# A change to a kernel

A Trainium2 kernel in raw Bass. Each change is traced through the code before it is run; then its result is given, and at the end why.

## The inputs

From the reference program:

~~~python
kernel_name = 'mk_xattn_ffn_d1_seqx_r8_8a40aa'
~~~

The reference program's inputs, by name, type and shape:

~~~text
x: float32 [4, 256, 128]
ctx_768: float32 [4, 256, 96]
L0_xattn_q_w: float32 [128, 128]
L0_xattn_q_b: float32 [128]
L0_xattn_kv_w: float32 [96, 256]
L0_xattn_kv_b: float32 [256]
L0_xattn_proj_w: float32 [128, 128]
L0_xattn_proj_b: float32 [128]
L0_ffn_ln1_w: float32 [128]
L0_ffn_ln2_w: float32 [128]
L0_ffn_Wq: float32 [128, 128]
L0_ffn_bq: float32 [128]
L0_ffn_Wk: float32 [128, 32]
L0_ffn_bk: float32 [32]
L0_ffn_Wv: float32 [128, 32]
L0_ffn_bv: float32 [32]
L0_ffn_qn_w: float32 [8]
L0_ffn_kn_w: float32 [8]
L0_ffn_Wg: float32 [8, 8]
L0_ffn_bg: float32 [8]
L0_ffn_Wo: float32 [128, 128]
L0_ffn_bo: float32 [128]
L0_ffn_Wr: float32 [128, 8]
L0_ffn_br: float32 [8]
L0_ffn_W1: float32 [8, 128, 512]
L0_ffn_b1: float32 [8, 512]
L0_ffn_W2: float32 [8, 256, 128]
L0_ffn_b2: float32 [8, 128]
~~~

## The kernel

This version passes the check below. Parts that the changes do not touch are left out, as marked.

~~~python
import numpy as np
import concourse.bass as bass
from concourse import mybir
from contextlib import ExitStack
B, T, C = 4, 256, 128
CD = 96
H, HD = 16, 8
G = 4
E, HID = 8, 256
P = 128
TT = T // P
NT = B * TT
QKV = C + 2 * G * HD
NPART = 3
ROWS = NPART * NPART * HD
SROWS = ROWS + 2
KROWS = 96
RING = 3
WRING = 3
PRING = 4
HALF = H // 2
BEATS = H // 4 * TT
SCALE = HD ** -0.5
NEWTON = 3
ET = NT + E - 1
SKIP = 1 << 20
W1_B = 2 * HID
W1C = W1_B + 2 * HID // P
C_QB, C_KB, C_LN1, C_LN2, C_QN, C_KN, C_BG, C_P, C_VB = 0, 1, 2, 3, 4, 5, 6, 7, 8
NCOL = C_VB + 1
N_I, N_IP, N_BEF = 0, P, 2 * P
NNUM = N_BEF + E * E
R_PB, R_BQKV, R_BO, R_BR = 0, C, C + QKV, 2 * C + QKV
NROW = R_BR + E
def transformer(nc, x, ctxT, cols, rows, wq, wk, wv, wp, wqkv, wg, wo, wr, w1, w2, b2, ident, tri, rope,
          revs, numbers, ones_row, q_rows, k_rows, k2_rows, h_rows, out):
    i32 = mybir.dt.int32
    fp32, bf16 = mybir.dt.float32, mybir.dt.bfloat16
    ALU, ACT, AX = mybir.AluOpType, mybir.ActivationFunctionType, mybir.AxisListType
    ctx = ExitStack()
    with ctx:
        def sb(name, shape, dt=fp32):
            return ctx.enter_context(nc.sbuf_tensor(name, shape, dt))
        def ps(name, cols):
            return ctx.enter_context(nc.psum_tensor(name, [P, cols], fp32))
        def sem(name):
            return ctx.enter_context(nc.semaphore(name))
        X = sb("X", [P, NT, C])
        CT = sb("CT", [CD, B * T])
        COL = sb("COL", [P, NCOL])
        ROW = sb("ROW", [P, NROW])
        WQ, WK, WV = sb("WQ", [C, C]), sb("WK", [CD, C]), sb("WV", [CD, C])
        WP, WQKV = sb("WP", [C, C]), sb("WQKV", [C, QKV])
        WG, WO, WR = sb("WG", [C, C]), sb("WO", [C, C]), sb("WR", [C, E])
        W1 = sb("W1", [C, E, W1C])
        W2 = sb("W2", [P, E, 2, C])
        BF = sb("BF", [E, C])
        BPT = sb("BPT", [E, NPART, C], bf16)
        BROW = sb("BROW", [KROWS, E * C], bf16)
        ID = sb("ID", [P, P])
        IDB = sb("IDB", [P, P], bf16)
        TRI = sb("TRI", [P, P])
        TRIB = sb("TRIB", [P, 4, P], bf16)
        ROPE = sb("ROPE", [P, TT, 2, HD])
        REV = sb("REV", [P, E])
        NEGHALF = sb("NEGHALF", [P, 64])
        QBS = sb("QBS", [P, 1])
        QNS = sb("QNS", [P, 1])
        BGH = sb("BGH", [P, 1])
        NUM = sb("NUM", [P, NNUM])
        BEFB = sb("BEFB", [P, P], bf16)
        PARTB = sb("PARTB", [P, P], bf16)
        ONEB = sb("ONEB", [P, P], bf16)
        XB = sb("XB", [P, NT, C])
        X1 = sb("X1", [P, NT, C])
        Z = sb("Z", [P, TT, C])
        VBT = sb("VBT", [C, P])
        PBV = sb("PBV", [P, C])
        ZB = sb("ZB", [P, NT, C])
        HR = sb("HR", [P, NT, 2, C])
        MV1 = sb("MV1", [P, NT, 2])
        ST = sb("ST", [P, NT, 6])
        SM1 = sb("SM1", [P, NT])
        XN = sb("XN", [P, NT, C])
        XNT = [sb(f"XNT{i}", [C, T]) for i in range(2)]
        QKF = [sb(f"QKF{i}", [P, 2, T]) for i in range(2)]
        R1 = [sb(f"R1{i}", [P, 2, T]) for i in range(2)]
        PT = [sb(f"PT{i}", [P, NPART, 2, T], bf16) for i in range(2)]
        QA = [sb(f"QA{i}", [P, H, T], bf16) for i in range(RING)]
        KA = [sb(f"KA{i}", [P, H, T], bf16) for i in range(RING)]
        VA = [sb(f"VA{i}", [P, TT, H, 32]) for i in range(B)]
        VB = [sb(f"VB{i}", [P, TT, G, 32]) for i in range(B)]
        NEGM = sb("NEGM", [P, TT, H])
        MHL = sb("MHL", [P, 2, 2, HALF, TT], bf16)
        MTS = sb("MTS", [2 * TT * HALF, 2, P], bf16)
        EX = [sb(f"EX{i}", [P, 4 * T]) for i in range(PRING)]
        OS = sb("OS", [P, 2 * T])
        RC = sb("RC", [P, 16, 2])
        ON = sb("ON", [P, 16, 16])
        ONT = sb("ONT", [C, T])
# ... lines 101 to 103 left out
        HT = sb("HT", [C, T])
        QKVS = sb("QKVS", [P, TT, QKV])
        NH2 = H + G
        SQ = sb("SQ", [P, TT, NH2 * HD])
        SSQ = sb("SSQ", [P, TT * NH2])
        RQ = sb("RQ", [P, TT * NH2])
        RT = sb("RT", [P, TT * NH2])
        ROT = sb("ROT", [P, TT, HD, NH2])
        ROTS = sb("ROTS", [P, TT, HD, NH2])
        QN = sb("QN", [P, TT, NH2 * HD])
        TH = sb("TH", [C, T])
        GT = sb("GT", [C, T])
        XP = sb("XP", [P, TT, C])
        SS3 = sb("SS3", [P, 4, TT])
        XPT = sb("XPT", [C, T])
        LG = sb("LG", [P, TT, E])
        MXL = sb("MXL", [P, 2, TT])
        EQ = sb("EQ", [P, TT, E])
        OH = sb("OH", [P, NT, E], bf16)
        CNT = sb("CNT", [P, E])
        OVER = sb("OVER", [P, E, NT])
        TILES = sb("TILES", [P, E])
        BEFT = sb("BEFT", [P, E, E])
        FIRST = sb("FIRST", [P, E])
        AFTER = sb("AFTER", [P, ET, E - 1])
        EJ = sb("EJ", [P, ET])
        EJI = sb("EJI", [1, ET], i32)
        PICK = sb("PICK", [P, 2, NT, E])
        RANK = sb("RANK", [P, 2, NT])
        PAST = sb("PAST", [P, NT, NT - 1])
        SLOT = sb("SLOT", [P, 2, NT])
        INROW = sb("INROW", [P, NT, P], bf16)
        INTILE = sb("INTILE", [P, NT, 3, ET], bf16)
        IDS = sb("IDS", [P, 3, ET])
        IDF = sb("IDF", [P, 2, ET])
        IDX = sb("IDX", [P, 2, ET], mybir.dt.uint32)
        GR = KA[(2 * B - 1) % RING][:, :, :].rearrange("p h t -> p (h t)").bitcast(fp32).rearrange("p (n c) -> p n c", n=NT)
        HJ = [sb(f"HJ{i}", [C, P]) for i in range(2)]
        WJ = [KA[(2 * B - 2) % RING][:, :, :].rearrange("p h t -> p (h t)").bitcast(fp32)[:, W1C * i:W1C * i + W1C]
              for i in range(WRING)]
        SJ = [sb(f"SJ{i}", [P, HID]) for i in range(2)]
        AJ = [sb(f"AJ{i}", [P, HID]) for i in range(2)]
        WARM = sb("WARM", [P, 1])
        S = [ps(f"S{i}", 1024) for i in range(2)]
        MXX = ps("MXX", 1024)
        MX = [MXX[:, 512 * i:512 * i + 512] for i in range(2)]
        O = ps("O", 512)
        MS = ps("MS", 512)
        MSB = MS[:, :].bitcast(bf16)
        U = [S[0][:, 512 * i:512 * i + 512] for i in range(2)]
        TRJ = S[1][:, 0:P]
        Y = O[:, 0:C]
        ld = {k: sem(f"ld_{k}") for k in ("x0", "x1", "ctx0", "ctx", "cols", "rows", "id", "wq", "wk", "wv", "wp", "wqkv",
                                          "tri", "rope", "wg", "wo", "wr", "w1", "w2", "b2", "rev", "num", "pad")}
        cst = sem("constants_ready")
        route_cst = sem("route_cst")
# ... lines 160 to 166 left out
        pool_step = sem("pool_step")
        scores = sem("scores")
        probs = sem("probs")
        masked = sem("masked")
# ... lines 171 to 175 left out
        mts = sem("mts")
        m_rows = [[sem(f"m_rows{i}_{half}") for half in range(2)] for i in range(RING)]
        mv1 = sem("mv1")
        rstd1 = sem("rstd1")
        xn = sem("xn")
        xn_t = sem("xn_t")
        xnt = sem("xnt")
        qk_ps = sem("qk_ps")
        v_ps = sem("v_ps")
        va = sem("va")
        vb = sem("vb")
        k0_ps = sem("k0_ps")
        qkf = sem("qkf")
        part1, rest1, part2, part3 = sem("part1"), sem("rest1"), sem("part2"), sem("part3")
        q_out = [sem(f"q_out{c}") for c in range(NPART)]
        k_out = [sem(f"k_out{c}") for c in range(NPART)]
        q_stacked = [sem(f"q_stacked{i}") for i in range(RING)]
        k_stacked = [sem(f"k_stacked{i}") for i in range(RING)]
        o_sb = sem("o_sb")
        o_t = sem("o_t")
        on = sem("on")
# ... lines 197 to 238 left out
        wj = sem("wj")
        u_ps = sem("u_ps")
        sj = sem("sj")
        aj = sem("aj")
        y_ps = sem("y_ps")
        done = sem("done")
        scattered = sem("scattered")
        block = ctx.enter_context(nc.Block())
        NE = 2 * B
        PAUSE = 3
        LAG = 7
        STEP = 4
        AT1 = {"pj": 19.5, "x1": 19.75, "rstd2": 20.75, "hz_t": 21.25, "ht": 21.5, "qkv": 22.25, "qkvs": 22.5,
               "squares": 22.75, "ssq": 24, "newton": 24.25, "qn": 26.25, "qn_t": 26.75, "qkf": 27, "rest1": 27.75,
               "part2": 28.5, "part3": 29, "z": 35}
        AT2 = {"gate": 19.5, "tanh": 19.75, "gt": 20.25, "wo": 20.75, "xp": 21, "ss3": 21.5, "rms3": 21.75,
               "xp_t": 22, "xpt": 22.25, "h2": 23.25, "router": 23.25, "lg": 23.75}
        BOTH = {"o_sb": 17, "o_t": 17.5, "on": 17.75, "on_t": 18.5, "ont": 18.75}
        def start(e):
            return BEATS * e + (PAUSE if e >= B else 0)
        def at(step, now):
            for table, first, n in ((AT1, 0, B), (AT2, B, B), (BOTH, 0, NE)):
                if step in table:
                    for b in range(n):
                        if now == start(b + first) + table[step]:
                            return b
                    return None
        ROUTE = int(start(NE - 1) + AT2["lg"]) + 1
        START = ROUTE + 4
        GATHERS = ROUTE + 3
        LAST = START + ET + 2
        TIMES = [i / STEP for i in range(STEP * LAST)]
        def attention_at(now, behind=0.0):
            for e in range(NE):
                beat = now - behind - start(e) - LAG
                if beat in range(BEATS):
                    return e, int(beat)
            return None
        def banks_at(now):
            for e in range(NE):
                beat = now - start(e)
                if 0 <= beat < BEATS and 2 * beat == int(2 * beat):
                    return e, list(range(int(nbanks(e) * beat / BEATS), int(nbanks(e) * (beat + 0.5) / BEATS)))
            return None, []
        def half_done(now, behind=0.0):
            for e in range(NE):
                for half in range(2):
                    if now - behind == start(e) + BEATS // 2 * (half + 1):
                        return e, half
            return None
        def routing(now, lag=0):
            return now == ROUTE + lag
        def expert_steps(now):
            return [now - START] if START - 1 <= now and now == int(now) else []
        def has_tile(j):
            return 0 <= j < ET
        def rows_of(n, lo, hi):
            if n < NT:
                return GR[:, n, lo:hi]
            j = n - NT
            return EX[j // 4][:, 2 * C * (j % 4) + lo:2 * C * (j % 4) + hi]
        def nbanks(e):
            return 16 if e < B else 12
        def bank_of(e, k):
            if e < B:
                u, q, half = k // 4, k // 2 % 2, k % 2
                return range(4 * u + 2 * half, 4 * u + 2 * half + 2), q, T
            u, w = k // 3, k % 3
            if w == 0:
                return range(4 * u, 4 * u + 4), 0, P
            return range(4 * u + 2 * (w - 1), 4 * u + 2 * w), 1, T
        def banks_before(e):
            return sum(nbanks(i) for i in range(e))
        def ring_uses(e):
            return e // RING + 1
        @block.sync
        def _(sp):
            sp.dma_start(X[:, 0:TT, :], x[:, 0:TT, :]).then_inc(ld["x0"], 16)
            sp.dma_start(CT[:, 0:T], ctxT[:, 0:T]).then_inc(ld["ctx0"], 16)
            sp.dma_start(WK[:, :], wk).then_inc(ld["wk"], 16)
            sp.dma_start(COL[:, :], cols).then_inc(ld["cols"], 16)
            sp.dma_start(X[:, TT:NT, :], x[:, TT:NT, :]).then_inc(ld["x1"], 16)
            sp.dma_start(CT[:, T:B * T], ctxT[:, T:B * T]).then_inc(ld["ctx"], 16)
            sp.dma_start(WV[:, :], wv).then_inc(ld["wv"], 16)
            for i in range(RING):
                sp.dma_start(KA[i][ROWS:SROWS, :, :].rearrange("p h t -> p (h t)").bitcast(fp32),
                             ones_row.broadcast_to([SROWS - ROWS, H * T // 2])).then_inc(ld["pad"], 16)
            def heads_of_k(e):
                return H if e < B else G
            def k_store(e, c):
                nk, k_e = heads_of_k(e), k_rows[e] if e < B else k2_rows[e - B]
                sp.dma_start(k_e[c].rearrange("i p t -> p i t"),
                             PT[e % 2][0:nk * HD, c, 1, None, :].broadcast_to([nk * HD, NPART, T])).then_inc(k_out[c], 16)
            def q_store(e, c):
                sp.dma_start(q_rows[e, c], PT[e % 2][:, c, 0, :]).then_inc(q_out[c], 16)
            def k_load(e, c):
                nk, k_e = heads_of_k(e), k_rows[e] if e < B else k2_rows[e - B]
                sp.wait_ge(k_out[c], 16 * (e + 1))
                sp.dma_start(KA[e % RING][c:ROWS:NPART, 0:nk, :].rearrange("p h t -> p (h t)"),
                             k_e[c].rearrange("i (d h) t -> (i d) (h t)", h=nk)).then_inc(k_stacked[e % RING], 16)
            def q_load(e, c):
                n = NPART * HD
                sp.wait_ge(q_out[c], 16 * (e + 1))
                sp.dma_start(QA[e % RING][n * c:n * c + n, :, :].rearrange("p h t -> p (h t)"),
                             q_rows[e, c].rearrange("(d h) t -> d (h t)", h=H)[:, None, :]
                             .broadcast_to([HD, NPART, H * T])).then_inc(q_stacked[e % RING], 16)
            def stack(e):
                for c, ready in enumerate((part1, part2, part3)):
                    sp.wait_ge(ready, 2 * e + 2)
                    q_store(e, c)
                    k_store(e, c)
                if e >= RING:
                    sp.wait_ge(scores, BEATS * (e - RING + 1))
                for c in range(NPART):
                    q_load(e, c)
                    k_load(e, c)
            def maxima_in(e, half):
                sp.wait_ge(mts, 2 * e + half + 1)
                sp.dma_start(QA[e % RING][ROWS:SROWS, HALF * half:HALF * half + HALF, :]
                             .rearrange("p h (q t) -> p (h q) t", q=TT), MTS[:, half, :]).then_inc(m_rows[e % RING][half], 16)
            def expert_weights(e):
                sp.dma_start(W1[:, e, :], w1[:, e, :]).then_inc(ld["w1"], 16)
                sp.dma_start(W2[:, e, :, :], w2[:, e, :, :]).then_inc(ld["w2"], 16)
            for c, ready in enumerate((part1, part2, part3)):
                sp.wait_ge(ready, 1)
                k_store(0, c)
                if c:
                    k_load(0, c - 1)
                if c == 1:
                    sp.wait_ge(part1, 2)
                    q_store(0, 0)
            sp.wait_ge(part2, 2)
            q_store(0, 1)
            k_load(0, 2)
            q_load(0, 0)
            sp.wait_ge(part3, 2)
            q_store(0, 2)
            q_load(0, 1)
            q_load(0, 2)
            sp.dma_start(TRI[:, :], tri).then_inc(ld["tri"], 16)
            sp.dma_start(WP[:, :], wp).then_inc(ld["wp"], 16)
            stack(1)
            sp.dma_start(WQKV[:, :], wqkv).then_inc(ld["wqkv"], 16)
            sp.dma_start(ROPE[:, :, :, :], rope).then_inc(ld["rope"], 16)
            maxima_in(0, 0)
            stack(2)
            maxima_in(0, 1)
            sp.dma_start(WG[:, :], wg).then_inc(ld["wg"], 16)
            sp.dma_start(WO[:, :], wo).then_inc(ld["wo"], 16)
            sp.dma_start(WR[:, :], wr).then_inc(ld["wr"], 16)
            sp.dma_start(REV[:, :], revs.broadcast_to([P, E])).then_inc(ld["rev"], 16)
            sp.dma_start(BF[:, :], b2).then_inc(ld["b2"], 16)
            sp.dma_start(NUM[:, :], numbers.broadcast_to([P, NNUM])).then_inc(ld["num"], 16)
            expert_weights(0)
            maxima_in(1, 0)
            expert_weights(1)
            maxima_in(1, 1)
            stack(3)
            expert_weights(2)
            maxima_in(2, 0)
            expert_weights(3)
            maxima_in(2, 1)
            expert_weights(4)
            maxima_in(3, 0)
            maxima_in(3, 1)
            for e in range(4, NE):
                stack(e)
                maxima_in(e, 0)
                maxima_in(e, 1)
                if e < NE - 1:
                    expert_weights(e + 1)
            for b in range(B):
                sp.wait_ge(h2, b + 1)
                sp.wait_ge(rr, b + 1)
                sp.dma_start(h_rows[T * b:T * b + T].rearrange("(t p) c -> p t c", p=P),
                             HR[:, TT * b:TT * b + TT, :, :].rearrange("p t a c -> p t (a c)"))\
                    .then_inc(h_stored[b], 16)
            sp.wait_ge(scattered, 16 * ET)
        @block.gpsimd
        def _(pool):
            n = [0]
            def link(ins):
                n[0] += 1
                ins.then_inc(pool_step, 1)
                pool.wait_ge(pool_step, n[0])
            def rsqrt(out_, in_, w, mult, eps):
                link(pool.tensor_scalar(out_, in_, mult, eps, ALU.mult, ALU.add))
                return pool.tensor_tensor(out_, out_, NEGHALF[:, 0:w], ALU.pow)
            link(pool.memset(NEGHALF[:, :], -0.5))
            def zero_values(V_, nh):
                link(pool.memset(V_[:, :, :, :], 0.0))
                v = V_[:, :, :, :].rearrange("p k (r s j) c -> p (k r) s j c", s=2, j=nh // 4)
                for s in range(2):
                    pool.memset(v[:, :, s, :, 16 + s:17 + s], 1.0).then_inc(va_zero, 1)
            def ln1_rstd(lo, hi):
                pool.wait_ge(mv1, hi // TT)
                rsqrt(SM1[:, lo:hi], MV1[:, lo:hi, 1], hi - lo, 1.0, 1e-5).then_inc(rstd1, (hi - lo) // TT)
            def split_rest(e):
                pool.wait_ge(part1, 2 * e + 2)
                pool.tensor_tensor(R1[e % 2][:, :, :], QKF[e % 2][:, :, :], PT[e % 2][:, 0, :, :],
                                   ALU.subtract).then_inc(rest1, 2)
            def split_last(e):
                pool.wait_ge(rest1, 2 * e + 2)
                pool.wait_ge(part2, 2 * e + 2)
                pool.tensor_tensor(PT[e % 2][:, 2, :, :], R1[e % 2][:, :, :], PT[e % 2][:, 1, :, :],
                                   ALU.subtract).then_inc(part3, 2)
            zero_values(VA[0], H)
            zero_values(VA[1], H)
# ... lines 447 to 461 left out
            def causal_masks():
                pool.wait_ge(ld["tri"], 16)
                for j in range(4):
                    pool.tensor_copy(TRIB[:, j, :], TRI[:, :]).then_inc(cst, 1)
            def projected_bias():
                pool.wait_ge(pbv, 1)
                pool.tensor_tensor(XB[:, :, :], X[:, :, :],
                                   PBV[:, None, :].broadcast_to([P, NT, C]), ALU.add).then_inc(xb_ready, 1)
            def routing_constants():
                pool.tensor_scalar(BEFB[:, :], TRI[:, :], -1.0, 1.0 / P, ALU.mult, ALU.min).then_inc(route_cst, 1)
                pool.memset(ONEB[:, :], 1.0).then_inc(route_cst, 1)
                pool.memset(PARTB[:, :], 1.0 / P).then_inc(route_cst, 1)
            def bias_part(step):
                if step == 0:
                    link(pool.memset(BROW[:, :], 0.0))
                elif step == 1:
                    pool.wait_ge(ld["b2"], 16)
                elif step % 2 == 0:
                    link(pool.tensor_copy(BPT[:, step // 2 - 1, :], BF[:, :]))
                elif step < 2 * NPART:
                    link(pool.tensor_tensor(BF[:, :], BF[:, :], BPT[:, step // 2 - 1, :], ALU.subtract))
                else:
                    for c in range(NPART):
                        pool.dma_start(BROW[c:c + 1, :], BPT[:, c, :]).then_inc(bias_rows, 16)
            def ln2_rstd(b):
                pool.wait_ge(mv2, b + 1)
                t0 = TT * b
                pool.tensor_tensor(SM2[:, 2:4, t0:t0 + TT], SM2[:, 0:2, t0:t0 + TT],
                                   NEGHALF[:, 0:2 * TT].rearrange("p (a t) -> p a t", a=2), ALU.pow).then_inc(rstd2, 1)
            def normed_residual(b):
                pool.wait_ge(rstd2, b + 1)
                for t in range(TT):
                    link(pool.tensor_scalar(Z[:, t, :], X1[:, TT * b + t, :], MV2[:, TT * b + t, 0:1],
                                            SM2[:, 2, TT * b + t:TT * b + t + 1], ALU.subtract, ALU.mult))
                pool.tensor_tensor(ZB[:, TT * b:TT * b + TT, :], Z[:, :, :],
                                   ROW[:, None, R_BO:R_BO + C].broadcast_to([P, TT, C]), ALU.add)\
                    .then_inc(z_ready, 1)
# ... lines 499 to 520 left out
            def rms3(b):
                pool.wait_ge(ss3, b + 1)
                if b:
                    pool.wait_ge(h2, b)
                    pool.wait_ge(oh, b)
                rsqrt(SS3[:, 1, :], SS3[:, 0, :], TT, 1.0 / C, 1e-6).then_inc(rstd3, 1)
            def causal(e, i):
                u, kt = i // 2, i % 2
                w = T if kt == 0 else P
                g = BEATS * e + i
                pool.wait_ge(probs, g + 1)
                v = EX[g % PRING][:, 0:4 * w].rearrange("p (j t) -> p j t", j=4)[:, :, 0:P]
                pool.affine_select(out=v, in_=v, pattern=[[0, 4], [1, P]], compare_op=ALU.is_ge, fill=0.0,
                                   base=0, channel_multiplier=-1).then_inc(masked, 1)
            def newton(b):
                pool.wait_ge(guess, b + 1)
                for step in range(NEWTON):
                    link(pool.tensor_tensor(RT[:, :], RQ[:, :], RQ[:, :], ALU.mult))
                    link(pool.tensor_tensor(RT[:, :], RT[:, :], SSQ[:, :], ALU.mult))
                    link(pool.tensor_scalar(RT[:, :], RT[:, :], -0.5, 1.5, ALU.mult, ALU.add))
                    last = pool.tensor_tensor(RQ[:, :], RQ[:, :], RT[:, :], ALU.mult)
                    if step < NEWTON - 1:
                        link(last)
                last.then_inc(rq, 1)
            for now in TIMES:
# ... lines 546 to 586 left out
                if now == GATHERS:
                    pool.wait_ge(idx, 1)
                    pool.wait_ge(pv, BEATS * NE)
                    for b in range(B):
                        pool.wait_ge(h_stored[b], 16)
# ... lines 592 to 602 left out
        def _(act):
# ... lines 604 to 606 left out
            def split_first(e):
                if e >= 2:
                    for c in range(NPART):
                        act.wait_ge(q_out[c], 16 * (e - 1))
                        act.wait_ge(k_out[c], 16 * (e - 1))
                act.wait_ge(qkf, 2 * e + 2)
                act.activation(PT[e % 2][:, 0, :, :], QKF[e % 2][:, :, :], ACT.Copy).then_inc(part1, 2)
            def split_second(e):
                act.wait_ge(rest1, 2 * e + 2)
                act.activation(PT[e % 2][:, 1, :, :], R1[e % 2][:, :, :], ACT.Copy).then_inc(part2, 2)
            def first_part(a, n):
                act.wait_ge(qkf, n)
                act.activation(PT[0][:, 0, a, :], QKF[0][:, a, :], ACT.Copy).then_inc(part1, 1)
            def second_part(a, n):
                act.wait_ge(rest1, n)
                act.activation(PT[0][:, 1, a, :], R1[0][:, a, :], ACT.Copy).then_inc(part2, 1)
            def normed_columns(b):
                act.wait_ge(xn_t, b + 1)
                if b >= 2:
                    act.wait_ge(qk_ps, b - 1)
                act.activation(XNT[b % 2][:, :], (MS, O)[b % 2][:, 0:T], ACT.Copy).then_inc(xnt, 1)
            def queries_and_keys(b):
                qkf_free(b)
                act.wait_ge(qk_ps, b + 1)
                act.activation(QKF[b % 2][:, 0, :], S[b // 2][:, 512 * (b % 2):512 * (b % 2) + T], ACT.Identity,
                               bias=QBS[:, :], scale=SCALE)
                act.activation(QKF[b % 2][:, 1, :], S[b // 2][:, 512 * (b % 2) + T:512 * (b % 2) + 2 * T], ACT.Identity,
                               bias=COL[:, C_KB:C_KB + 1]).then_inc(qkf, 2)
            def values(b):
                act.wait_ge(v_ps, b + 1)
                act.wait_ge(va_zero, 2 * b + 2)
                V_ = (MX[0], MX[1], MS[:, :], O[:, :])[b][:, 0:T].rearrange("p (k s j c) -> p k s j c", s=2, j=4, c=HD)
                for s in range(2):
                    last = act.activation(
                        VA[b][:, :, :, 8 * s:8 * s + 8].rearrange("p t (r s j) c -> p (t r) s j c", s=2, j=4)[:, :, s, :, :],
                        V_[:, :, s, :, :], ACT.Copy)
                last.then_inc(va, 1)
            def load_expert(n):
                act.wait_ge(experts_of, 1)
                return act.value_load(EJI[0:1, n:n + 1], min_val=0, max_val=E - 1)
            def copy_expert(n):
                expert = load_expert(n)
                if n >= WRING:
                    act.wait_ge(aj, n - WRING + 1)
                act.activation(WJ[n % WRING][:, :], W1[:, :, :].rearrange("p e f -> p (e f)")
                               [:, bass.ds(expert * W1C, W1C)], ACT.Copy).then_inc(wj, 1)
# ... lines 653 to 667 left out
            def qkf_free(e):
                if e >= 2:
                    act.wait_ge(rest1, 2 * e - 2)
                    act.wait_ge(part1, 2 * e - 2)
            act.wait_ge(ld["cols"], 16)
            act.wait_ge(k0_ps, 1)
# ... lines 674 to 687 left out
            split_second(1)
            values(0)
            values(1)
            queries_and_keys(2)
            split_first(2)
            split_second(2)
            values(2)
            values(3)
            for now in TIMES:
                half = half_done(now, 0.25)
                if half:
                    e, hf = half
                    act.wait_ge(m_t, 2 * e + hf + 1)
                    if e:
                        act.wait_ge(m_rows[(e - 1) % RING][hf], 16 * ring_uses(e - 1))
                    act.activation(MTS[:, hf, :], MSB[0:2 * TT * HALF, 0:P], ACT.Copy).then_inc(mts, 1)
                attended = attention_at(now, 0.5)
                if attended:
                    e, beat = attended
                    g = BEATS * e + beat
                    w = 4 * T if e < B or beat % 2 == 0 else 4 * P
                    act.wait_ge(scores, g + 1)
                    if g >= PRING:
                        act.wait_ge(pv, g - PRING + 1)
                    act.activation(EX[g % PRING][:, 0:w], S[g % 2][:, 0:w], ACT.Exp).then_inc(probs, 1)
                b = at("o_sb", now)
                if b is not None:
                    act.wait_ge(pv, BEATS * (b + 1))
                    if b:
                        act.wait_ge(o_t, b)
# ... lines 718 to 734 left out
                if b is not None:
# ... lines 736 to 742 left out
                    split_first(e)
                b = at("part2", now)
                if b is not None:
                    split_second(b + B)
# ... lines 747 to 779 left out
        def _(dve):
            n = [0]
            def link(ins):
                n[0] += 1
                ins.then_inc(dve_step, 1)
                dve.wait_ge(dve_step, n[0])
            def statistics(src, st, mv):
                for t in range(TT):
                    last = dve.bn_stats(st[:, t, :], src[:, t, :])
                link(last)
                for t in range(TT):
                    last = dve.bn_aggr(mv[:, t, :], st[:, t, :])
                return last
            def maxima(e, k):
                heads, q, w = bank_of(e, k)
                g = banks_before(e) + k
                if k in (0, nbanks(e) // 2) and e:
                    dve.wait_ge(mhl, 2 * e - 1 + (k > 0))
                dve.wait_ge(mx_scores, g + 1)
                dve.tensor_reduce(out=NEGM[:, q, heads[0]:heads[-1] + 1],
                                  in_=MX[g % 2][:, 0:len(heads) * w].rearrange("p (h t) -> p h t", t=w),
                                  axis=AX.X, op=ALU.max, negate=True).then_inc(mx_taken, 1)
            def minus_maxima(e, half):
                dve.wait_ge(mx_taken, banks_before(e) + nbanks(e) // 2 * (half + 1))
                if e:
                    dve.wait_ge(m_t, 2 * e - 1 + half)
                m = NEGM[:, :, HALF * half:HALF * half + HALF].rearrange("p q h -> p h q")
                link(dve.tensor_copy(MHL[:, half, 0, :, :], m))
                dve.tensor_tensor(MHL[:, half, 1, :, :], m, MHL[:, half, 0, :, :], ALU.subtract).then_inc(mhl, 1)
            def rest_part(a, n):
                dve.wait_ge(part1, n)
                dve.tensor_tensor(R1[0][:, a, :], QKF[0][:, a, :], PT[0][:, 0, a, :], ALU.subtract).then_inc(rest1, 1)
            def last_part(a, n):
                dve.wait_ge(rest1, n)
                dve.wait_ge(part2, n)
                dve.tensor_tensor(PT[0][:, 2, a, :], R1[0][:, a, :], PT[0][:, 1, a, :], ALU.subtract).then_inc(part3, 1)
            def total(out_, in_):
                return dve.tensor_reduce(out=out_, in_=in_, axis=AX.X, op=ALU.add)
# ... lines 818 to 851 left out
            def indices():
                dve.wait_ge(ids, 1)
                link(dve.tensor_copy(IDS[:, :, :], MX[1][:, 0:3 * ET].rearrange("p (a j) -> p a j", a=3)))
                dve.scalar_tensor_tensor(IDX[:, 0, :], IDS[:, 2, :], float(P), IDS[:, 1, :], ALU.mult, ALU.add)\
                    .then_inc(idx, 1)
                link(dve.scalar_tensor_tensor(IDF[:, 0, :], IDS[:, 2, :], float(P), IDS[:, 1, :], ALU.mult, ALU.add))
                link(dve.scalar_tensor_tensor(IDF[:, 1, :], IDS[:, 0, :], -float(SKIP), IDF[:, 0, :],
                                              ALU.mult, ALU.add))
                dve.tensor_scalar(IDX[:, 1, :], IDF[:, 1, :], float(SKIP), None, ALU.add).then_inc(idx_out, 1)
# ... lines 861 to 881 left out
            def ln1_stats(b):
                t0 = TT * b
                statistics(X[:, t0:t0 + TT, :], ST[:, t0:t0 + TT, :], MV1[:, t0:t0 + TT, :]).then_inc(mv1, 1)
            def ln1(b):
                dve.wait_ge(rstd1, b + 1)
                for t in range(TT * b, TT * b + TT):
                    last = dve.tensor_scalar(XN[:, t, :], X[:, t, :], MV1[:, t, 0:1], SM1[:, t:t + 1],
                                             ALU.subtract, ALU.mult)
                last.then_inc(xn, 1)
            dve.wait_ge(ld["x0"], 16)
            ln1_stats(0)
            ln1(0)
            dve.wait_ge(ld["x1"], 16)
            for b in range(1, B):
                ln1_stats(b)
            rest_part(1, 1)
            ln1(1)
            last_part(1, 1)
            ln1(2)
            rest_part(0, 2)
            last_part(0, 2)
            ln1(3)
            for now in TIMES:
                half = half_done(now)
                if half:
                    minus_maxima(*half)
                e, banks = banks_at(now)
                for kk in banks:
                    maxima(e, kk)
                b = at("on", now)
                if b is not None:
                    dve.wait_ge(o_t, b + 1)
# ... lines 914 to 1033 left out
        def _(pe):
            last_reader = [None]
            def take_misc(reader, count):
                if last_reader[0]:
                    pe.wait_ge(*last_reader[0])
                last_reader[0] = (reader, count)
            def mm(out_, lhsT, rhs, start=True, stop=True, **kw):
                return nc.tensor.matmul(out_, lhsT, rhs, start=start, stop=stop, **kw)
            def transposes(done, src, w=C):
                for t in range(TT):
                    last = nc.tensor.transpose(MS[:, P * t:P * t + P], src[:, t, :], ID[:, :])
                last.then_inc(done, 1)
            def score_beat(e, i):
                u, kt = i // 2, i % 2
                g = BEATS * e + i
                if i % (BEATS // 2) == 0:
                    pe.wait_ge(m_rows[e % RING][i // (BEATS // 2)], 16 * ring_uses(e))
                if (e, i) == (0, 0):
                    pe.wait_ge(ld["pad"], 16 * RING)
                    pe.wait_ge(qkf, 2 * B)
                if g >= 2:
                    pe.wait_ge(probs, g - 1)
                qa, ka = QA[e % RING], KA[e % RING]
                for j in range(4):
                    if e < B:
                        last = mm(S[g % 2][:, T * j:T * j + T], ka[0:SROWS, 4 * u + j, P * kt:P * kt + P],
                                  qa[0:SROWS, 4 * u + j, :])
                    elif kt == 0:
                        if j % 2 == 0:
                            last = mm(S[g % 2][:, T * j:T * j + 2 * T], ka[0:SROWS, u, 0:P],
                                      qa[0:SROWS, 4 * u + j:4 * u + j + 2, :])
                    elif j == 0:
                        last = mm(S[g % 2][:, 0:4 * P], ka[0:SROWS, u, P:T], qa[0:SROWS, 4 * u:4 * u + 4, P:T])
                last.then_inc(scores, 1)
            def max_bank(e, k):
                heads, q, w = bank_of(e, k)
                g = banks_before(e) + k
                if k == 0:
                    pe.wait_ge(q_stacked[e % RING], 16 * NPART * ring_uses(e))
                    pe.wait_ge(k_stacked[e % RING], 16 * NPART * ring_uses(e))
                    if e == 0:
                        pe.wait_ge(va, 2)
                if g >= 2:
                    pe.wait_ge(mx_taken, g - 1)
                qa, ka, m = QA[e % RING], KA[e % RING], MX[g % 2]
                causal = e >= B
                for slot, h in enumerate(heads):
                    last = mm(m[:, w * slot:w * slot + w], qa[0:ROWS, h, P * q:P * q + P],
                              ka[0:ROWS, h if e < B else h // 4, 0:w],
                              stop=not causal, skip_group_check=causal, start=not causal or slot == 0)
                if causal:
                    if e == B and k == 0:
                        pe.wait_ge(cst, 8)
                    nh = len(heads)
                    last = mm(m[:, 0:nh * w].rearrange("p (h t) -> p h t", t=w)[:, :, w - P:w], IDB[:, :],
                              TRIB[:, 0:nh, :], start=False, skip_group_check=True)
                last.then_inc(mx_scores, 1)
            def pv_beat(e, i):
                u, kt = i // 2, i % 2
                g = BEATS * e + i
                r, s = u // 2, u % 2
                if i == 0:
                    if e < B:
                        pe.wait_ge(va, B)
                    else:
                        pe.wait_ge(vb, 2 * (e - B + 1))
                    if e:
                        pe.wait_ge(o_sb, e)
                if e < B:
                    pe.wait_ge(probs, g + 1)
                else:
                    pe.wait_ge(masked, g - BEATS * B + 1)
                w, q0 = (T, 0) if e < B or kt == 0 else (P, P)
                for j in range(4):
                    V_ = VA[e][:, kt, 4 * u + j, :] if e < B else VB[e - B][:, kt, u, :]
                    last = mm(O[32 * j:32 * j + 32, T * r + q0:T * r + q0 + w], V_,
                              EX[g % PRING][:, w * j:w * j + w], start=s == 0 and kt == 0, stop=s == 1 and kt == 1,
                              tile_position=(0, 32 * j), skip_group_check=True)
                last.then_inc(pv, 1)
            def rank_tokens():
                pe.wait_ge(route_cst, 3)
                pe.wait_ge(mx_taken, banks_before(NE))
                pe.wait_ge(oh, B)
                rank = MX[0][:, 0:NT * E].rearrange("p (t e) -> p t e", e=E)
                mm(rank, BEFB[:, :], OH[:, :, :], stop=False, skip_group_check=True)
                for t in range(NT):
                    oh_ = OH[:, t:t + 1, :]
                    if t < NT - 1:
                        later = NT - 1 - t
                        mm(rank[:, t + 1:NT, :], PARTB[:, :], oh_.broadcast_to([P, later, E]), start=False,
                           skip_group_check=True)
                    last = mm(MX[0][:, NT * E:NT * E + E], PARTB[:, :], oh_[:, 0, :], start=False,
                              skip_group_check=True)
                last.then_inc(ranks, 1)
            def name_slots():
                pe.wait_ge(places, 1)
                for t in range(NT):
                    last = mm(MX[1][:, 0:3 * ET], INROW[:, t, :], INTILE[:, t, :, :].rearrange("p a j -> p (a j)"),
                              start=t == 0, stop=t == NT - 1)
                last.then_inc(ids, 1)
            expert = {}
            def load_expert(n):
                pe.wait_ge(experts_of, 1)
                expert[n] = pe.value_load(EJI[0:1, n:n + 1], min_val=0, max_val=E - 1)
            W2F = W2[:, :, :, :].rearrange("p e k c -> p (e k c)")
            def expert_step(s):
                if s == -1:
                    pe.wait_ge(ld["w2"], 16 * E)
                    pe.wait_ge(bias_rows, 16 * NPART)
                    pe.wait_ge(probs, BEATS * NE)
                if has_tile(s + 1):
                    n = s + 1
# ... lines 1146 to 1149 left out
                if has_tile(s):
# ... lines 1151 to 1155 left out
                    for c in range(2 * HID // P):
                        last = mm(U[n % 2][:, P * c:P * c + P], WJ[n % WRING][:, P * c:P * c + P], HJ[n % 2][:, :])
                    last.then_inc(u_ps, 1)
                    load_expert(n)
                if has_tile(s - 1):
                    n = s - 1
                    pe.wait_ge(aj, n + 1)
                    if n:
                        pe.wait_ge(done, n)
                    else:
                        pe.wait_ge(o_sb, NE)
                    mm(Y, ONEB[0:KROWS, :], BROW[:, bass.ds(expert[n] * C, C)], stop=False)
                    for c in range(2):
                        last = mm(Y, AJ[n % 2][:, P * c:P * c + P],
                                  W2F[:, bass.ds(expert[n] * (2 * C) + C * c, C)], start=False, stop=c == 1)
                    last.then_inc(y_ps, 1)
            def normed_columns(b):
                pe.wait_ge(xn, b + 1)
                if b >= 2:
                    pe.wait_ge(xnt, b - 1)
                for t in range(TT):
                    last = nc.tensor.transpose((MS, O)[b % 2][:, P * t:P * t + P], XN[:, TT * b + t, :], ID[:, :])
                last.then_inc(xn_t, 1)
            def queries(b):
                pe.wait_ge(xnt, b + 1)
                mm(S[b // 2][:, 512 * (b % 2):512 * (b % 2) + T], WQ[:, :], XNT[b % 2][:, :]).then_inc(qk_ps, 1)
            def values(b):
                for t in range(TT):
                    last = mm((MX[0], MX[1], MS, O)[b][:, C * t:C * t + C], CT[:, T * b + P * t:T * b + P * t + P], WV[:, :])
                last.then_inc(v_ps, 1)
            pe.wait_ge(ld["wk"], 16)
            pe.wait_ge(ld["ctx0"], 16)
            mm(MX[0][:, 0:T], WK[:, :], CT[:, 0:T]).then_inc(k0_ps, 1)
            pe.wait_ge(ld["id"], 16)
            normed_columns(0)
# ... lines 1191 to 1193 left out
            for b in range(1, B):
                mm(S[b // 2][:, 512 * (b % 2) + T:512 * (b % 2) + 2 * T], WK[:, :], CT[:, T * b:T * b + T])
            normed_columns(1)
            normed_columns(2)
# ... lines 1198 to 1209 left out
            last_reader[0] = (va, 3)
            for now in TIMES:
                e, banks = banks_at(now)
                for kk in banks:
                    max_bank(e, kk)
                if attention_at(now):
                    score_beat(*attention_at(now))
                if attention_at(now, 2.5):
                    pv_beat(*attention_at(now, 2.5))
                half = half_done(now, 0.25)
                if half:
                    e, hf = half
                    take_misc(mts, 2 * e + hf + 1)
                    pe.wait_ge(mhl, 2 * e + hf + 1)
                    if e == 0:
                        pe.wait_ge(cst, 2)
                    nc.tensor.transpose(MSB[0:2 * TT * HALF, 0:P], MHL[:, hf, :, :, :].rearrange("p a h t -> p (a h t)"),
                                        IDB[:, :]).then_inc(m_t, 1)
                b = at("hz_t", now)
# ... lines 1229 to 1233 left out
                if b is not None:
# ... lines 1235 to 1238 left out
                    for t in range(TT):
                        last = mm(MS[:, QKV * t:QKV * t + QKV], HT[:, P * t:P * t + P], WQKV[:, :])
                    last.then_inc(qkv_ps, 1)
                b = at("qn_t", now)
# ... lines 1243 to 1251 left out
                if b is not None:
# ... lines 1253 to 1256 left out
                    for t in range(TT):
                        last = mm(MS[:, C * t:C * t + C], GT[:, P * t:P * t + P], WO[:, :])
                    last.then_inc(wo_ps, 1)
                b = at("xp_t", now)
# ... lines 1261 to 1265 left out
                if b is not None:
# ... lines 1267 to 1270 left out
                    for t in range(TT):
                        last = mm(MS[:, E * t:E * t + E], XPT[:, P * t:P * t + P], WR[:, :])
                    last.then_inc(lg_ps, 1)
                b = at("o_t", now)
# ... lines 1275 to 1291 left out
                if b is not None:
                    take_misc(x1, b + 1)
                    pe.wait_ge(ont, b + 1)
                    for t in range(TT):
                        last = mm(MS[:, C * t:C * t + C], ONT[:, P * t:P * t + P], WP[:, :])
                    last.then_inc(pj, 1)
                b = at("gate", now)
                if b is not None:
# ... lines 1300 to 1302 left out
                    pe.wait_ge(ont, b + 5)
                    mm(MS[:, 0:T], WG[:, :], ONT[:, :]).then_inc(gate_ps, 1)
                if now == 2.5:
                    take_misc(pbv, 1)
                    pe.wait_ge(vbt, 1)
                    pe.wait_ge(ld["wp"], 16)
                    mm(MS[:, 0:C], VBT[:, :], WP[:, :]).then_inc(vb_ps, 1)
                if routing(now):
                    rank_tokens()
# ... lines 1312 to 1315 left out
_INS = ("x", "ctxT", "cols", "rows", "wq", "wk", "wv", "wp", "wqkv", "wg", "wo", "wr", "w1", "w2", "b2",
        "ident", "tri", "rope", "revs", "numbers", "ones_row")
def rope_table():
    inv = (1.0 / 10000.0 ** (np.arange(0, HD, 2, dtype=np.float32) / HD)).astype(np.float32)
    f = np.arange(T, dtype=np.float32)[:, None] * inv[None, :]
    c, s = np.cos(f).astype(np.float32), np.sin(f).astype(np.float32)
    return np.stack([np.concatenate([c, c], 1), np.concatenate([-s, s], 1)], 1)
def layout(x, ctx_768, L0_xattn_q_w, L0_xattn_q_b, L0_xattn_kv_w, L0_xattn_kv_b, L0_xattn_proj_w,
# ... lines 1324 to 1327 left out
    def by_quadrant(w):
        return np.ascontiguousarray(np.asarray(w).reshape(2, 2, 4, HD, C).transpose(0, 2, 1, 3, 4).reshape(C, C))
    def by_column(w):
        w = np.asarray(w)
        return w.reshape(*w.shape[:-1], -1, HD).swapaxes(-1, -2)
    def flat(w):
        return w.reshape(*w.shape[:-2], -1)
    def joint(q, k, v):
        return np.concatenate([flat(np.concatenate([by_column(q), by_column(k)], -1)), v], -1)
# ... lines 1337 to 1343 left out
    cols[:, C_BG] = np.tile(L0_ffn_bg, H)
# ... lines 1345 to 1372 left out
def program(nc, shapes):
    aps = [nc.dram_tensor(f"in_{k}", s, d, kind="ExternalInput").ap() for k, s, d in shapes]
    bf16 = mybir.dt.bfloat16
    q_rows = nc.dram_tensor("q_rows", [2 * B, NPART, H * HD, T], bf16, kind="Internal").ap()
    k_rows = nc.dram_tensor("k_rows", [B, NPART, NPART, H * HD, T], bf16, kind="Internal").ap()
    k2_rows = nc.dram_tensor("k2_rows", [B, NPART, NPART, G * HD, T], bf16, kind="Internal").ap()
    h_rows = nc.dram_tensor("h_rows", [B * T, 2 * C], mybir.dt.float32, kind="Internal").ap()
    out = nc.dram_tensor("out_0", [B * T, C], mybir.dt.float32, kind="ExternalOutput").ap()
    transformer(nc, *aps, q_rows, k_rows, k2_rows, h_rows, out)
def kernel(**inputs):
    import concourse.bacc as bacc
    from concourse.bass_utils import run_bass_kernel_spmd
    arrays = layout(**{k: np.asarray(v) for k, v in inputs.items()})
    nc = bacc.Bacc("TRN2", target_bir_lowering=False, num_devices=1)
    program(nc, [(k, arrays[k].shape, mybir.dt.from_np(arrays[k].dtype)) for k in _INS])
    r = run_bass_kernel_spmd(nc, [{f"in_{k}": arrays[k] for k in _INS}], core_ids=[0])
    return r.results[0]["out_0"].reshape(B, T, C)
~~~

## The check

Each version is built for the chip and then run in the instruction-level simulator with its race detector on. The run must end, and the outputs must be finite and agree with the reference within bounds. A version can fail by a data race, a semaphore race, a deadlock, NaN or inf, wrong values, a read of memory that it has not written, or a refusal by the build. The simulator fills memory that was never written with NaN and refuses most reads of bytes that still belong to an earlier tile.

## Change 1, to the kernel above

~~~diff
--- before.py
+++ after.py
@@ -13,8 +13,8 @@
 QKV = C + 2 * G * HD
 NPART = 3
 ROWS = NPART * NPART * HD
-SROWS = ROWS + 2
 KROWS = 96
+MROWS = KROWS + 2
 RING = 3
 WRING = 3
 PRING = 4
@@ -184,6 +184,7 @@
         v_ps = sem("v_ps")
         va = sem("va")
         vb = sem("vb")
+        padded = sem("padded")
         k0_ps = sem("k0_ps")
         qkf = sem("qkf")
         part1, rest1, part2, part3 = sem("part1"), sem("rest1"), sem("part2"), sem("part3")
@@ -245,7 +246,7 @@
         scattered = sem("scattered")
         block = ctx.enter_context(nc.Block())
         NE = 2 * B
-        PAUSE = 3
+        PAUSE = 2
         LAG = 7
         STEP = 4
         AT1 = {"pj": 19.5, "x1": 19.75, "rstd2": 20.75, "hz_t": 21.25, "ht": 21.5, "qkv": 22.25, "qkvs": 22.5,
@@ -320,9 +321,10 @@
             sp.dma_start(X[:, TT:NT, :], x[:, TT:NT, :]).then_inc(ld["x1"], 16)
             sp.dma_start(CT[:, T:B * T], ctxT[:, T:B * T]).then_inc(ld["ctx"], 16)
             sp.dma_start(WV[:, :], wv).then_inc(ld["wv"], 16)
-            for i in range(RING):
-                sp.dma_start(KA[i][ROWS:SROWS, :, :].rearrange("p h t -> p (h t)").bitcast(fp32),
-                             ones_row.broadcast_to([SROWS - ROWS, H * T // 2])).then_inc(ld["pad"], 16)
+            def ones_rows(i):
+                sp.wait_ge(padded, i + 1)
+                sp.dma_start(KA[i][KROWS:MROWS, :, :].rearrange("p h t -> p (h t)").bitcast(fp32),
+                             ones_row.broadcast_to([MROWS - KROWS, H * T // 2])).then_inc(ld["pad"], 16)
             def heads_of_k(e):
                 return H if e < B else G
             def k_store(e, c):
@@ -342,23 +344,37 @@
                 sp.dma_start(QA[e % RING][n * c:n * c + n, :, :].rearrange("p h t -> p (h t)"),
                              q_rows[e, c].rearrange("(d h) t -> d (h t)", h=H)[:, None, :]
                              .broadcast_to([HD, NPART, H * T])).then_inc(q_stacked[e % RING], 16)
-            def stack(e):
+            def parts_out(e):
                 for c, ready in enumerate((part1, part2, part3)):
                     sp.wait_ge(ready, 2 * e + 2)
                     q_store(e, c)
                     k_store(e, c)
+            def stacks_in(e):
                 if e >= RING:
                     sp.wait_ge(scores, BEATS * (e - RING + 1))
                 for c in range(NPART):
                     q_load(e, c)
                     k_load(e, c)
+            def stack(e):
+                if e >= RING:
+                    sp.wait_ge(scores, BEATS * (e - RING + 1))
+                for c, ready in enumerate((part1, part2, part3)):
+                    sp.wait_ge(ready, 2 * e + 2)
+                    q_store(e, c)
+                    k_store(e, c)
+                    if c:
+                        q_load(e, c - 1)
+                        k_load(e, c - 1)
+                q_load(e, NPART - 1)
+                k_load(e, NPART - 1)
             def maxima_in(e, half):
                 sp.wait_ge(mts, 2 * e + half + 1)
-                sp.dma_start(QA[e % RING][ROWS:SROWS, HALF * half:HALF * half + HALF, :]
+                sp.dma_start(QA[e % RING][KROWS:MROWS, HALF * half:HALF * half + HALF, :]
                              .rearrange("p h (q t) -> p (h q) t", q=TT), MTS[:, half, :]).then_inc(m_rows[e % RING][half], 16)
             def expert_weights(e):
                 sp.dma_start(W1[:, e, :], w1[:, e, :]).then_inc(ld["w1"], 16)
                 sp.dma_start(W2[:, e, :, :], w2[:, e, :, :]).then_inc(ld["w2"], 16)
+            ones_rows(0)
             for c, ready in enumerate((part1, part2, part3)):
                 sp.wait_ge(ready, 1)
                 k_store(0, c)
@@ -377,35 +393,40 @@
             q_load(0, 2)
             sp.dma_start(TRI[:, :], tri).then_inc(ld["tri"], 16)
             sp.dma_start(WP[:, :], wp).then_inc(ld["wp"], 16)
+            ones_rows(1)
             stack(1)
+            ones_rows(2)
             sp.dma_start(WQKV[:, :], wqkv).then_inc(ld["wqkv"], 16)
             sp.dma_start(ROPE[:, :, :, :], rope).then_inc(ld["rope"], 16)
             maxima_in(0, 0)
             stack(2)
             maxima_in(0, 1)
+            parts_out(3)
             sp.dma_start(WG[:, :], wg).then_inc(ld["wg"], 16)
             sp.dma_start(WO[:, :], wo).then_inc(ld["wo"], 16)
             sp.dma_start(WR[:, :], wr).then_inc(ld["wr"], 16)
             sp.dma_start(REV[:, :], revs.broadcast_to([P, E])).then_inc(ld["rev"], 16)
             sp.dma_start(BF[:, :], b2).then_inc(ld["b2"], 16)
             sp.dma_start(NUM[:, :], numbers.broadcast_to([P, NNUM])).then_inc(ld["num"], 16)
+            maxima_in(1, 0)
             expert_weights(0)
-            maxima_in(1, 0)
+            stacks_in(3)
+            maxima_in(1, 1)
             expert_weights(1)
-            maxima_in(1, 1)
-            stack(3)
             expert_weights(2)
             maxima_in(2, 0)
             expert_weights(3)
             maxima_in(2, 1)
             expert_weights(4)
             maxima_in(3, 0)
+            stack(4)
             maxima_in(3, 1)
             for e in range(4, NE):
-                stack(e)
+                if e + 1 < NE:
+                    stack(e + 1)
                 maxima_in(e, 0)
                 maxima_in(e, 1)
-                if e < NE - 1:
+                if e + 1 < NE:
                     expert_weights(e + 1)
             for b in range(B):
                 sp.wait_ge(h2, b + 1)
@@ -694,7 +715,7 @@
             values(2)
             values(3)
             for now in TIMES:
-                half = half_done(now, 0.25)
+                half = half_done(now, 1)
                 if half:
                     e, hf = half
                     act.wait_ge(m_t, 2 * e + hf + 1)
@@ -888,6 +909,11 @@
                     last = dve.tensor_scalar(XN[:, t, :], X[:, t, :], MV1[:, t, 0:1], SM1[:, t:t + 1],
                                              ALU.subtract, ALU.mult)
                 last.then_inc(xn, 1)
+            def clear_padding(i):
+                for A in (QA[i], KA[i]):
+                    last = dve.memset(A[P // 2:P, :, :].rearrange("p h t -> p (h t)").bitcast(fp32), 0.0)
+                last.then_inc(padded, 1)
+            clear_padding(0)
             dve.wait_ge(ld["x0"], 16)
             ln1_stats(0)
             ln1(0)
@@ -901,6 +927,8 @@
             rest_part(0, 2)
             last_part(0, 2)
             ln1(3)
+            clear_padding(1)
+            clear_padding(2)
             for now in TIMES:
                 half = half_done(now)
                 if half:
@@ -1056,14 +1084,14 @@
                 qa, ka = QA[e % RING], KA[e % RING]
                 for j in range(4):
                     if e < B:
-                        last = mm(S[g % 2][:, T * j:T * j + T], ka[0:SROWS, 4 * u + j, P * kt:P * kt + P],
-                                  qa[0:SROWS, 4 * u + j, :])
+                        last = mm(S[g % 2][:, T * j:T * j + T], ka[0:P, 4 * u + j, P * kt:P * kt + P],
+                                  qa[0:P, 4 * u + j, :])
                     elif kt == 0:
                         if j % 2 == 0:
-                            last = mm(S[g % 2][:, T * j:T * j + 2 * T], ka[0:SROWS, u, 0:P],
-                                      qa[0:SROWS, 4 * u + j:4 * u + j + 2, :])
+                            last = mm(S[g % 2][:, T * j:T * j + 2 * T], ka[0:P, u, 0:P],
+                                      qa[0:P, 4 * u + j:4 * u + j + 2, :])
                     elif j == 0:
-                        last = mm(S[g % 2][:, 0:4 * P], ka[0:SROWS, u, P:T], qa[0:SROWS, 4 * u:4 * u + 4, P:T])
+                        last = mm(S[g % 2][:, 0:4 * P], ka[0:P, u, P:T], qa[0:P, 4 * u:4 * u + 4, P:T])
                 last.then_inc(scores, 1)
             def max_bank(e, k):
                 heads, q, w = bank_of(e, k)
@@ -1078,8 +1106,8 @@
                 qa, ka, m = QA[e % RING], KA[e % RING], MX[g % 2]
                 causal = e >= B
                 for slot, h in enumerate(heads):
-                    last = mm(m[:, w * slot:w * slot + w], qa[0:ROWS, h, P * q:P * q + P],
-                              ka[0:ROWS, h if e < B else h // 4, 0:w],
+                    last = mm(m[:, w * slot:w * slot + w], qa[0:KROWS, h, P * q:P * q + P],
+                              ka[0:KROWS, h if e < B else h // 4, 0:w],
                               stop=not causal, skip_group_check=causal, start=not causal or slot == 0)
                 if causal:
                     if e == B and k == 0:
@@ -1216,7 +1244,7 @@
                     score_beat(*attention_at(now))
                 if attention_at(now, 2.5):
                     pv_beat(*attention_at(now, 2.5))
-                half = half_done(now, 0.25)
+                half = half_done(now, 0.75)
                 if half:
                     e, hf = half
                     take_misc(mts, 2 * e + hf + 1)
~~~

### Trace

**1. The diff in order.**
- Constants: `SROWS` (74) goes; `MROWS` = 98. New semaphore `padded`. `PAUSE` 3 to 2, so starts are 0, 8, 16, 24, 34, 42, 50, 58.
- SP: `ones_rows(i)` writes KA[i] partitions 96:98 after `padded`. `stack` is interleaved; `parts_out` and `stacks_in` are new. `maxima_in` writes QA partitions 96:98.
- SP order: `ones_rows(0..2)` placed, `parts_out(3)` earlier, `stacks_in(3)` between the maxima of 1, `stack(4)` before `maxima_in(3, 1)`, later `stack(e + 1)` before `maxima_in(e, 0)`.
- ACT's MTS copy moves from +0.25 to +1; PE's transpose of MHL moves from +0.25 to +0.75.
- DVE: `clear_padding(i)` zeroes partitions 64:128 of QA[i] and KA[i].
- PE: score matmuls contract over 0:128, max matmuls over 0:96.

**2. Are all newly read rows written and numerically neutral?** Scores read 128 rows. Rows 0:72 come from `q_load` (24c to 24c+24) and `k_load` (`c:ROWS:NPART`). Rows 72:96 and 98:128 hold the memset zeros in both operands. Rows 96:98 hold ones in KA and the negated maxima in QA. The product sum is the old one. Max matmuls stop at 96, so the ones and maxima rows stay out. In the second and third use of a ring slot nobody writes 72:96 or 98:128, so the zeros remain. KA for e >= 4 uses only 4 heads, whose padding was cleared in all 16. Values hold.

**3. Does the memset race with loads into rows 64:72?** `clear_padding` increments `padded` on the KA memset only; the QA memset precedes it on DVE, whose queue is strict FIFO, and the two touch different tensors. `ones_rows(0)` waits for 1 before any slot-0 load; `ones_rows(1)` precedes `stack(1)`; `ones_rows(2)` precedes `stack(2)`. Every load into slot i is therefore issued after `padded >= i + 1`. PE reads only after `q_stacked`/`k_stacked`, and for the ones rows after `pe.wait_ge(ld["pad"], 16 * RING)`, 48 from three DMAs. Closed by `sp.wait_ge(padded, i + 1)`.

**4. Is the memset legal?** The start partition is 64, 64 partitions, 16·256 bf16 = 2048 fp32 words per partition, aligned, in SBUF. The ones source is broadcast to [2, 2048], as before. No space is added.

**5. Can `padded` deadlock the prologue?** `clear_padding(0)` is DVE's first instruction and waits for nothing, so SP passes `ones_rows(0)`. `clear_padding(1)` comes after `ln1(3)`. DVE before it waits for x0, x1, rstd1 and the parts of batch 0. X loads are issued before `ones_rows(0)`; the parts need WK, CT and the projection weights, none of them after `ones_rows(1)` in the printed SP text. Only `tri`, `wp` and later loads lie near or after. ACT's `split_first(1)` has no out-wait, since e < 2. The wait is met.

**6. Stores and counts.** `k_load(e, c)` waits 16(e+1) of `k_out[c]`. Each e still stores each c once. `parts_out(3)` follows `stack(2)`, whose loads waited for 48; `stacks_in(3)` waits for 64, with exactly four stores issued. In the new `stack`, load c-1 follows store c on another semaphore. No wait can be met by a different increment.

**7. Ring reuse.** `stacks_in(3)` waits `scores >= 8`, all of e=0. `stack(4)` waits 16, `stack(5)` 24, `stack(7)` 40. Each is 8(e-2), which covers the last reader of that slot; TensorE matmuls complete in program order, as the Trainium skill's TensorE page states, so the max matmuls are covered also. `maxima_in(3, 0)` is after `stacks_in(3)`, and `maxima_in(4, 0)` after `stack(4)`. The QA rows 96:98 are safe.

**8. Does SP now wait for something that needs its own later DMA?**
- `stacks_in(3)` needs e=0 scores, whose maxima were sent earlier. It stands before `maxima_in(1, 1)`, first needed by PE at 8+7+4 = 19, while e=0 scores end at 14.
- `stack(4)` needs parts of 4, done at 28.5 and 29; `maxima_in(3, 1)` is first needed at PE time 35.
- `stack(5)` needs parts at 37; `maxima_in(4, 0)` is needed at 41 by PE and at 47 by ACT's MTS reuse.
- `stack(6)`: 45 against 49, scores 32 come at 38.
- `stack(7)`: 53 against 57, scores 40 come at 48, with `maxima_in(4, 1)` already sent.
- PT reuse: `split_first(5)` waits 64, met by `parts_out(3)`; `split_first(6)` waits 80, met by `stack(4)`; `split_first(7)` waits 96, met by `stack(5)`.

All program positions are consistent.

**9. `parts_out(3)` before `maxima_in(1, 0)`.** It needs the three parts of batch 3. PE's first score at 7 requires `qkf` 8, so QKF of batch 3 exists by then. `split_first(3)` needs q_out and k_out 32, supplied by `stack(1)`. The exact positions of the splits of 3 on ACT and GpSimd are in left-out lines, as is the time of `bias_part(1)` with its wait for `b2`, now issued after `parts_out(3)`. A cycle would need one of those to fall after time 15, or the b2 wait ahead of the split. The printed lines show neither; this stays a residual risk.

**10. The MS bank with the shifted transpose.** PE takes MS at start+4.75 and +8.75, ACT reads at +5 and +9. Coincidences:
- `wo` of b=0 is at 34+20.75 = 54.75, as is the transpose of (6, 0). PE's half block comes first, then `wo` waits for mts, which ACT gives at 55 in the first block of its loop. ACT waits there for `m_t`, already issued, and `m_rows` of (5, 0), already sent.
- `qn_t` of b=2 is at 42.75, beside (4, 1). The same order: mts at 43, then `qkf`.
- b=3 gives 50.75 with (5, 1), likewise.

Other pairs such as `hz_t` 21.25/`ht` 21.5 and `qkv`/`qkvs` do not straddle. `take_misc` names mts as the reader, so no bank conflict either.

**11. MHL and MTS reuse.** DVE waits `m_t >= 2e - 1 + half`, emitted by PE at the previous round's +0.75, well before. ACT waits for the previous `m_rows`. Scores at start+7 follow mts at start+5, and start+11 follows +9. `PAUSE` = 2 gives e=4 a start of 34, after its parts at 29.

**12. Late aliases.** GR and WJ lie over KA[1] and KA[0], whose upper rows are now read by scores. The gathers wait `pv` for all 64 beats; ACT copies experts after `experts_of`, which follows routing, after all its own `scores` waits. Closed.

**13. Weighing.** No printed line yields a fault. The riskiest new access is the read of rows 72:128, closed by `clear_padding` with `sp.wait_ge(padded, i + 1)` and the `pad` wait. The remaining doubt is the unseen position of batch 3's splits against `parts_out(3)`. The forecast is a pass.

Verdict before the run: it passes the check (chance of passing: 82 in 100).

### Result

The version passed the check. It also gave the right result on a Trainium2 chip.

## Why change 1 passed

A near version read memory that it had not written, or went out of bounds:

~~~text
RuntimeError: Attempt to read data for sbuf tensor QA0 (id: 56) accessed memory that's partially uninitialized
~~~

From that version to this one (the hunks that bear on the fault; 7 others are left out):

~~~diff
--- before.py
+++ after.py
@@ -14,6 +14,6 @@
 NPART = 3
 ROWS = NPART * NPART * HD
-SROWS = ROWS + 2
 KROWS = 96
+MROWS = KROWS + 2
 RING = 3
 WRING = 3
@@ -185,4 +185,5 @@
         va = sem("va")
         vb = sem("vb")
+        padded = sem("padded")
         k0_ps = sem("k0_ps")
         qkf = sem("qkf")
@@ -321,7 +322,8 @@
             sp.dma_start(CT[:, T:B * T], ctxT[:, T:B * T]).then_inc(ld["ctx"], 16)
             sp.dma_start(WV[:, :], wv).then_inc(ld["wv"], 16)
-            for i in range(RING):
-                sp.dma_start(KA[i][ROWS:SROWS, :, :].rearrange("p h t -> p (h t)").bitcast(fp32),
-                             ones_row.broadcast_to([SROWS - ROWS, H * T // 2])).then_inc(ld["pad"], 16)
+            def ones_rows(i):
+                sp.wait_ge(padded, i + 1)
+                sp.dma_start(KA[i][KROWS:MROWS, :, :].rearrange("p h t -> p (h t)").bitcast(fp32),
+                             ones_row.broadcast_to([MROWS - KROWS, H * T // 2])).then_inc(ld["pad"], 16)
             def heads_of_k(e):
                 return H if e < B else G
@@ -353,11 +356,24 @@
                     q_load(e, c)
                     k_load(e, c)
+            def stack(e):
+                if e >= RING:
+                    sp.wait_ge(scores, BEATS * (e - RING + 1))
+                for c, ready in enumerate((part1, part2, part3)):
+                    sp.wait_ge(ready, 2 * e + 2)
+                    q_store(e, c)
+                    k_store(e, c)
+                    if c:
+                        q_load(e, c - 1)
+                        k_load(e, c - 1)
+                q_load(e, NPART - 1)
+                k_load(e, NPART - 1)
             def maxima_in(e, half):
                 sp.wait_ge(mts, 2 * e + half + 1)
-                sp.dma_start(QA[e % RING][ROWS:SROWS, HALF * half:HALF * half + HALF, :]
+                sp.dma_start(QA[e % RING][KROWS:MROWS, HALF * half:HALF * half + HALF, :]
                              .rearrange("p h (q t) -> p (h q) t", q=TT), MTS[:, half, :]).then_inc(m_rows[e % RING][half], 16)
             def expert_weights(e):
                 sp.dma_start(W1[:, e, :], w1[:, e, :]).then_inc(ld["w1"], 16)
                 sp.dma_start(W2[:, e, :, :], w2[:, e, :, :]).then_inc(ld["w2"], 16)
+            ones_rows(0)
             for c, ready in enumerate((part1, part2, part3)):
                 sp.wait_ge(ready, 1)
@@ -378,5 +394,7 @@
             sp.dma_start(TRI[:, :], tri).then_inc(ld["tri"], 16)
             sp.dma_start(WP[:, :], wp).then_inc(ld["wp"], 16)
+            ones_rows(1)
             stack(1)
+            ones_rows(2)
             sp.dma_start(WQKV[:, :], wqkv).then_inc(ld["wqkv"], 16)
             sp.dma_start(ROPE[:, :, :, :], rope).then_inc(ld["rope"], 16)
@@ -889,4 +910,9 @@
                                              ALU.subtract, ALU.mult)
                 last.then_inc(xn, 1)
+            def clear_padding(i):
+                for A in (QA[i], KA[i]):
+                    last = dve.memset(A[P // 2:P, :, :].rearrange("p h t -> p (h t)").bitcast(fp32), 0.0)
+                last.then_inc(padded, 1)
+            clear_padding(0)
             dve.wait_ge(ld["x0"], 16)
             ln1_stats(0)
@@ -902,4 +928,6 @@
             last_part(0, 2)
             ln1(3)
+            clear_padding(1)
+            clear_padding(2)
             for now in TIMES:
                 half = half_done(now)
@@ -1057,12 +1085,12 @@
                 for j in range(4):
                     if e < B:
-                        last = mm(S[g % 2][:, T * j:T * j + T], ka[0:KROWS, 4 * u + j, P * kt:P * kt + P],
-                                  qa[0:KROWS, 4 * u + j, :])
+                        last = mm(S[g % 2][:, T * j:T * j + T], ka[0:P, 4 * u + j, P * kt:P * kt + P],
+                                  qa[0:P, 4 * u + j, :])
                     elif kt == 0:
                         if j % 2 == 0:
-                            last = mm(S[g % 2][:, T * j:T * j + 2 * T], ka[0:KROWS, u, 0:P],
-                                      qa[0:KROWS, 4 * u + j:4 * u + j + 2, :])
+                            last = mm(S[g % 2][:, T * j:T * j + 2 * T], ka[0:P, u, 0:P],
+                                      qa[0:P, 4 * u + j:4 * u + j + 2, :])
                     elif j == 0:
-                        last = mm(S[g % 2][:, 0:4 * P], ka[0:KROWS, u, P:T], qa[0:KROWS, 4 * u:4 * u + 4, P:T])
+                        last = mm(S[g % 2][:, 0:4 * P], ka[0:P, u, P:T], qa[0:P, 4 * u:4 * u + 4, P:T])
                 last.then_inc(scores, 1)
             def max_bank(e, k):
~~~

The easiest place to break was the wider contraction. `max_bank` reads `qa[0:KROWS, ...]`, 96 rows, and `score_beat` reads all 128, while `q_load` and `k_load` fill only rows 0 to 71. `dve.memset(A[P // 2:P, :, :]...)` in `clear_padding` writes rows 64 to 127 of every QA and KA slot. `sp.wait_ge(padded, i + 1)` in `ones_rows` keeps the ones rows and the slot's later loads behind that memset. The zeros add nothing to the products, and with `KROWS:MROWS` the ones and maxima sit in rows 96 and 97, outside the maxima's contraction.

The near version had no `clear_padding`. It read 96 rows in the scores and, since no `max_bank` hunk is printed among those that bear on the fault, presumably in the maxima too. Its extra rows were 72 and 73, so QA rows 74 to 95 were never written. The message names QA0 as partially uninitialized. The first reader is likely `max_bank(0, 0)`, which comes before any score beat and before the maxima rows 72 and 73 are filled; the message does not name the instruction. The rule, that these matmuls may not read never-written memory, comes from the check's text and the message.

With zeros alone but the old row positions, maxima rows left by an earlier use of the slot would enter later maxima (not run).

The trace in hindsight. The forecast was right. Step 2 decided it by accounting for all 128 rows, and step 3 supplied the ordering through `padded`. Step 10's list of coincidences is incomplete: `wo` of b=1 falls at 62.75 together with the transpose of (7, 0), and the same mts wait closes it. Step 9 rested on left-out lines for the splits of batch 3 and the time of the `b2` wait; the pass settles that no cycle forms there. Step 5 also leaned partly on unseen prologue lines and is settled the same way. The chip run gave the right result as well, so the verdict does not rest on the simulator alone.

To carry over. When a matmul's contraction is widened over padding rows, check for each operand and each buffer slot that every added row is written before the first reader, including the earlier maxima pass, and that rows holding extra terms lie outside any contraction that must not include them.
